# A change to a kernel

A Trainium2 kernel in raw Bass. Each change is traced through the code before it is run; then its result is given, and at the end why.

## The inputs

From the reference program:

~~~python
kernel_name = 'mk_flamingo_gated_d1_seqx_r4_b8c6f4'
~~~

The reference program's inputs, by name, type and shape:

~~~text
x: float32 [128, 128, 256]
ctx_1024: float32 [128, 128, 256]
g_xattn: float32 [1]
g_ffn: float32 [1]
L0_xattn_Wq: float32 [256, 256]
L0_xattn_bq: float32 [256]
L0_xattn_Wk: float32 [256, 256]
L0_xattn_bk: float32 [256]
L0_xattn_Wv: float32 [256, 256]
L0_xattn_bv: float32 [256]
L0_xattn_Wo: float32 [256, 256]
L0_xattn_bo: float32 [256]
L0_ffn_w_gate: float32 [1024, 256]
L0_ffn_w_up: float32 [1024, 256]
L0_ffn_w_down: float32 [256, 1024]
~~~

## The kernel

This version passes the check below.

~~~python
import concourse.bass as bass
from concourse import mybir
from contextlib import ExitStack
F32 = mybir.dt.float32
F32R = mybir.dt.float32r
F16 = mybir.dt.float16
BF16 = mybir.dt.bfloat16
ALU = mybir.AluOpType
ACT = mybir.ActivationFunctionType
AX = mybir.AxisListType
P = 128
BANK = 512
HI, LO = 0, 1
TERMS = ((HI, HI), (LO, HI), (HI, LO))
Q_STACK, K_STACK = (HI, LO, HI), (HI, HI, LO)
LN_EPS = 1e-5
QUANT_MIN = 1e-5
QMAX = 127.0
ROUND16 = 1536.0
ROUND32 = 12582912.0
MASKED = -1e30
def flamingo_block(nc, x, ctx_in, g_x, g_f, wq, bq, wk, bk, wv, bv, wo, bo, w_gate, w_up, w_down, out):
    N_SEQ, T, D = x.shape
    INNER = w_gate.shape[0]
    HEADS, HD = 16, D // 16
    DC = D // P
    IC = INNER // P
    HPC = P // HD
    VW = 32
    HALF = INNER // 2
    PAIR_HD = 2 * HD
    STACK = len(TERMS) * PAIR_HD
    HB = HEADS // (2 * DC)
    PAIRS = N_SEQ // 2
    assert T == P and DC == 2 and HALF == BANK and PAIRS > 6
    SCALE = float(HD) ** -0.5
    es = ExitStack()
    with es:
        def sb(name, shape, dt=F32):
            return es.enter_context(nc.sbuf_tensor(name, shape, dt))
        def sem(name):
            return es.enter_context(nc.semaphore(name))
        psum = es.enter_context(nc.psum_tensor("psum", [P, 8 * BANK], F32))
        def bank(b, n=1):
            return psum[:, b * BANK:(b + n) * BANK]
        ident = sb("ident", [P, P])
        ident16 = sb("ident16", [P, P], F16)
        ones = sb("ones", [P, P])
        ident_b = sb("ident_b", [P, P], BF16)
        causal = sb("causal", [P, P], BF16)
        minus_half = sb("minus_half", [P, 2])
        w_t = [sb(f"w_t{n}", [P, 2, DC, D], F32R) for n in range(4)]
        wg_t = sb("wg_t", [P, DC, INNER], F16)
        wu_t = sb("wu_t", [P, DC, INNER], F16)
        wd_t = sb("wd_t", [P, IC, D], F16)
        bq_c = sb("bq_c", [P, DC])
        bk_c = sb("bk_c", [P, DC])
        bv_c = sb("bv_c", [P, DC])
        bo_b = sb("bo_b", [P, D])
        bo_eff = sb("bo_eff", [P, D])
        gates = sb("gates", [P, 2])
        tgates = sb("tgates", [P, 2])
        wabs = sb("wabs", [P, 3])
        wmean = sb("wmean", [P, 3])
        wscale = sb("wscale", [P, 3])
        cst = sb("cst", [P, 4])
        x_in = sb("x_in", [P, 2, D])
        c_in = sb("c_in", [P, 2, D])
        xb = sb("xb", [P, 3, 2, D])
        xn = sb("xn", [P, 2, D])
        xn_t = sb("xn_t", [P, 2, DC, 2 * P], F32R)
        c_t = sb("c_t", [P, 2, DC, 2 * P], F32R)
        q_t = sb("q_t", [P, 2, DC, 2, P], F32R)
        k_t = sb("k_t", [P, 2, DC, 2, P], F32R)
        q_stk = [sb(f"q_stk{n}", [STACK, HB, DC, 2, P], F32R) for n in range(2)]
        k_stk = [sb(f"k_stk{n}", [STACK, 2, HB, DC, 2, P], F32R) for n in range(2)]
        v_sb = sb("v_sb", [P, 2, 2, HEADS, VW])
        o_t = sb("o_t", [P, 2, DC, P], F32R)
        row_max = sb("row_max", [P, HEADS])
        row_rcp = sb("row_rcp", [P, HEADS])
        x1 = sb("x1", [P, 2, D])
        xq_t = sb("xq_t", [P, DC, P], F16)
        st1 = sb("st1", [P, 2, 6])
        mv1 = sb("mv1", [P, 2, 2])
        ln1 = sb("ln1", [P, 2, 3])
        st2 = sb("st2", [P, 6])
        mv2 = sb("mv2", [P, 2])
        ln2 = sb("ln2", [P, 4])
        sm = sb("sm", [P, 2, 16])
        (X_MAX, X_SCALE, X_RCP, X_FACTOR, G_FACTOR, H_OWN, H_MAX, H_SCALE, H_RCP, H_FACTOR, Y_FACTOR) = range(11)
        def row(scales, parity, column):
            return scales[:, parity, column:column + 1]
        X_V = x.rearrange("(n s) t d -> n t s d", s=2)
        C_V = ctx_in.rearrange("(n s) t d -> n t s d", s=2)
        x_ld, c_ld = sem("x_ld"), sem("c_ld")
        w_in = [sem(f"w_in{n}") for n in range(4)]
        g_in = [sem(f"g_in{n}") for n in range(3)]
        b_in, gates_in = sem("b_in"), sem("gates_in")
        made = sem("made")
        zeroed, vz = sem("zeroed"), sem("vz")
        w_tr = sem("w_tr")
        w_hi = sem("w_hi")
        w_lo = sem("w_lo")
        tg_done = sem("tg_done")
        bvb_done = sem("bvb_done")
        wof_done = sem("wof_done")
        bo_mm = sem("bo_mm")
        dset = sem("dset")
        abs_done = sem("abs_done")
        abs_mm = sem("abs_mm")
        g_rnd, tern = sem("g_rnd"), sem("tern")
        g_tr = sem("g_tr")
        g_ev = sem("g_ev")
        setup = ExitStack()
        def tmp(name, shape, dt=F32):
            return setup.enter_context(nc.sbuf_tensor(name, shape, dt))
        zeros = tmp("zeros", [P, P])
        w_nat = tmp("w_nat", [P, 4, DC, D])
        wo_f = tmp("wo_f", [P, DC, D])
        g_nat = tmp("g_nat", [P, 3, 2 * INNER])
        g_tern = tmp("g_tern", [P, 3, 2 * INNER], F16)
        bv_b = tmp("bv_b", [P, DC, P])
        with nc.Block() as block:
            @block.sync
            def _(sp):
                for n, w in enumerate((wq, wk)):
                    rows = w.rearrange("(h c e) i -> c e h i", h=HB, c=DC)
                    for c in range(DC):
                        sp.dma_start(w_nat[:, n, c, :], rows[c]).then_inc(w_in[n], 16)
                for n, w in ((2, wv), (3, wo)):
                    sp.dma_start(w_nat[:, n], w.rearrange("(c p) i -> p c i", p=P)).then_inc(w_in[n], 32)
                for n, w in enumerate((w_gate, w_up)):
                    sp.dma_start(g_nat[:, n, :].rearrange("p (c i) -> p c i", i=D),
                                 w.rearrange("(c p) i -> p c i", p=P)).then_inc(g_in[n], 16)
                sp.dma_start(g_nat[:, 2, :].rearrange("p (c i) -> p c i", i=INNER),
                             w_down.rearrange("(c p) i -> p c i", p=P)).then_inc(g_in[2], 16)
                sp.dma_start(c_in[:, :, :], C_V[0]).then_inc(c_ld, 32)
                sp.dma_start(x_in[:, :, :], X_V[0]).then_inc(x_ld, 32)
            @block.scalar
            def _(act):
                for n, g in enumerate((g_x, g_f)):
                    act.dma_start(gates[:, n:n + 1], g.rearrange("(a d) -> a d", a=1).to_broadcast((P, 1))).then_inc(gates_in, 16)
                with nc.allow_non_contiguous_dma(reason="a few hundred bias values"):
                    for dst, src in ((bq_c, bq), (bk_c, bk)):
                        rows = src.rearrange("(h c e one) -> c e h one", h=HB, c=DC, one=1)
                        for c in range(DC):
                            act.dma_start(dst[:, c:c + 1], rows[c]).then_inc(b_in, 16)
                    act.dma_start(bv_c[:, :], bv.rearrange("(c p) -> p c", p=P)).then_inc(b_in, 16)
                act.dma_start(bo_b[:, :], bo.rearrange("(a d) -> a d", a=1).to_broadcast((P, D))).then_inc(b_in, 16)
                act.wait_ge(gates_in, 2 * 16)
                nc.scalar.activation(tgates[:, :], gates[:, :], ACT.Tanh).then_inc(tg_done, 1)
                act.wait_ge(tg_done, 1)
                for n in range(4):
                    act.wait_ge(w_tr, n + 1)
                    nc.scalar.activation(w_t[n][:, HI].rearrange("p c o -> p (c o)"), bank(n), ACT.Identity,
                                         scale=(SCALE, 1.0, 1.0, tgates[:, 0:1])[n]).then_inc(w_hi, 1)
                for n in range(3):
                    act.wait_ge(g_rnd, n + 1)
                    nc.scalar.activation(g_tern[:, n, :], g_nat[:, n, :], ACT.Copy, bias=-ROUND32).then_inc(tern, 1)
            @block.gpsimd
            def _(pool):
                nc.gpsimd.memset(ones[:, :], 1.0).then_inc(made, 1)
                pool.wait_ge(made, 1)
                nc.gpsimd.affine_select(out=ident[:, :], in_=ones[:, :], compare_op=ALU.is_equal, fill=0.0, base=0,
                                        pattern=[[1, P]], channel_multiplier=-1).then_inc(made, 1)
                pool.wait_ge(made, 2)
                nc.gpsimd.tensor_copy(ident16[:, :], ident[:, :]).then_inc(made, 1)
                nc.gpsimd.memset(minus_half[:, :], -0.5)
                nc.gpsimd.tensor_copy(ident_b[:, :], ident[:, :])
                nc.gpsimd.memset(zeros[:, :], 0.0).then_inc(zeroed, 1)
                pool.wait_ge(zeroed, 1)
                nc.gpsimd.affine_select(out=causal[:, :], in_=zeros[:, :], compare_op=ALU.is_ge, fill=MASKED, base=0,
                                        pattern=[[-1, P]], channel_multiplier=1)
                for n in range(2):
                    nc.gpsimd.memset(k_stk[n][:, :, :, :, :, :].bitcast(F32), 0.0)
                nc.gpsimd.memset(v_sb[:, :, :, :, HD:VW], 0.0).then_inc(vz, 1)
                pool.wait_ge(vz, 1)
                nc.gpsimd.memset(v_sb[:, :, :, :, HD:HD + 1], 1.0).then_inc(vz, 1)
                pool.wait_ge(vz, 2)
            @block.tensor
            def _(pe):
                pe.wait_ge(made, 3)
                for n in range(4):
                    pe.wait_ge(w_in[n], 32)
                    for ic in range(DC):
                        for oc in range(DC):
                            at = n * BANK + ic * D + oc * P
                            last = nc.tensor.transpose(psum[:, at:at + P], w_nat[:, n, oc, ic * P:(ic + 1) * P], ident[:, :])
                    last.then_inc(w_tr, 1)
                pe.wait_ge(abs_done, 3)
                nc.tensor.matmul(bank(5)[:, 0:3], ones[:, :], wabs[:, :], start=True, stop=True).then_inc(abs_mm, 1)
                pe.wait_ge(bvb_done, 1)
                pe.wait_ge(wof_done, 1)
                for ic in range(DC):
                    last = nc.tensor.matmul(bank(4)[:, 0:D], bv_b[:, ic, :], wo_f[:, ic, :], start=ic == 0, stop=ic == DC - 1)
                last.then_inc(bo_mm, 1)
                for n in range(3):
                    pe.wait_ge(tern, n + 1)
                    if n == 1:
                        pe.wait_ge(w_lo, 4)
                        pe.wait_ge(wof_done, 1)
                    b0 = (6, 0, 2)[n]
                    dst = bank(b0, 2).bitcast(F16)
                    for k in range(IC):
                        for c in range(DC):
                            if n < 2:
                                src, at = g_tern[:, n, k * D + c * P:k * D + (c + 1) * P], c * INNER + k * P
                            else:
                                src, at = g_tern[:, n, c * INNER + k * P:c * INNER + (k + 1) * P], k * D + c * P
                            last = nc.tensor.transpose(dst[:, at:at + P], src, ident16[:, :])
                    last.then_inc(g_tr, 1)
            @block.vector
            def _(dve):
                steps = [0]
                def link(ins):
                    steps[0] += 1
                    ins.then_inc(dset, 1)
                    dve.wait_ge(dset, steps[0])
                def sum_abs(n):
                    dve.wait_ge(g_in[n], 16)
                    nc.vector.tensor_reduce(out=wabs[:, n:n + 1], in_=g_nat[:, n, :], axis=AX.X, op=ALU.add,
                                            apply_absolute_value=True).then_inc(abs_done, 1)
                def low_part(n):
                    dve.wait_ge(w_hi, n + 1)
                    lo, hi = (w_t[n][:, part].rearrange("p c o -> p (c o)") for part in (LO, HI))
                    nc.vector.scalar_tensor_tensor(out=lo, in0=bank(n), scalar=(SCALE, 1.0, 1.0, tgates[:, 0:1])[n],
                                                   in1=hi.bitcast(F32), op0=ALU.mult, op1=ALU.subtract).then_inc(w_lo, 1)
                sum_abs(0)
                low_part(0)
                low_part(1)
                sum_abs(1)
                low_part(2)
                low_part(3)
                nc.vector.tensor_scalar(wo_f[:, :, :].rearrange("p c o -> p (c o)"), bank(3), tgates[:, 0:1], None,
                                        ALU.mult).then_inc(wof_done, 1)
                dve.wait_ge(b_in, 6 * 16)
                nc.vector.tensor_copy(bv_b[:, :, :], bv_c[:, :].unsqueeze(2).to_broadcast((P, DC, P))).then_inc(bvb_done, 1)
                sum_abs(2)
                dve.wait_ge(abs_mm, 1)
                link(nc.vector.tensor_scalar(wmean[:, :], bank(5)[:, 0:3], 1.0 / (INNER * D), QUANT_MIN, ALU.mult, ALU.max))
                link(nc.vector.reciprocal(wscale[:, :], wmean[:, :]))
                link(nc.vector.tensor_scalar(cst[:, 0:1], wmean[:, 0:1], 0.5 / QMAX, None, ALU.mult))
                link(nc.vector.tensor_scalar(cst[:, 1:2], cst[:, 0:1], wmean[:, 1:2], 1.0 / QMAX, ALU.mult, ALU.mult))
                link(nc.vector.tensor_scalar(cst[:, 2:3], wmean[:, 2:3], tgates[:, 1:2], 1.0 / QMAX, ALU.mult, ALU.mult))
                for n in range(3):
                    v = g_nat[:, n, :]
                    link(nc.vector.tensor_scalar(v, v, wscale[:, n:n + 1], 1.0, ALU.mult, ALU.min))
                    nc.vector.tensor_scalar(v, v, -1.0, ROUND32, ALU.max, ALU.add).then_inc(g_rnd, 1)
                nc.vector.tensor_scalar(bq_c[:, :], bq_c[:, :], SCALE, None, ALU.mult)
                dve.wait_ge(bo_mm, 1)
                nc.vector.scalar_tensor_tensor(out=bo_eff[:, :], in0=bo_b[:, :], scalar=tgates[:, 0:1],
                                               in1=bank(4)[:, 0:D], op0=ALU.mult, op1=ALU.add)
                for n, dst in enumerate((wg_t, wu_t, wd_t)):
                    dve.wait_ge(g_tr, n + 1)
                    nc.vector.tensor_copy(dst[:, :, :].rearrange("p a b -> p (a b)"),
                                          bank((6, 0, 2)[n], 2).bitcast(F16)).then_inc(g_ev, 1)
                dve.wait_ge(g_ev, 3)
        setup.close()
        x_f = sb("x_f", [P, DC * 2 * P])
        c_f = sb("c_f", [P, DC * 2 * P])
        q_f = sb("q_f", [P, DC * 2 * P])
        k_f = sb("k_f", [P, DC * 2 * P])
        s_low = sb("s_low", [P, HEADS, P])
        prob_t = sb("prob_t", [P, HEADS, P])
        o_raw = sb("o_raw", [P, 4 * P])
        o_n = sb("o_n", [P, D])
        xc = sb("xc", [P, D])
        xq = sb("xq", [P, D], F16)
        th = sb("th", [P, 2, HALF])
        gu = sb("gu", [P, 2, HALF])
        h = sb("h", [P, 2, HALF])
        hq = sb("hq", [P, INNER], F16)
        h_t = sb("h_t", [P, INNER], F16)
        y = sb("y", [P, 2, D])
        k_ld, q_ld = sem("k_ld"), sem("q_ld")
        y_st = [sem("y_st0"), sem("y_st1")]
        ctx_cp, k_cp, xn_cp, q_cp = sem("ctx_cp"), sem("k_cp"), sem("xn_cp"), sem("q_cp")
        ctx_tr, ctx_hi, ctx_lo = sem("ctx_tr"), sem("ctx_hi"), sem("ctx_lo")
        ln1_st = sem("ln1_st")
        ln1_ag = sem("ln1_ag")
        ln1_sm = sem("ln1_sm")
        ln1_rs = sem("ln1_rs")
        xn_ok = sem("xn_ok")
        xn_tr, xn_hi, xn_lo = sem("xn_tr"), sem("xn_hi"), sem("xn_lo")
        k_mm, k_hi, k_lo = sem("k_mm"), sem("k_hi"), sem("k_lo")
        q_mm, q_hi, q_lo = sem("q_mm"), sem("q_hi"), sem("q_lo")
        v_mm, v_ok = sem("v_mm"), sem("v_ok")
        xb_ok = sem("xb_ok")
        s_mm = [sem("s_mm0"), sem("s_mm1")]
        s_max = [sem("s_max0"), sem("s_max1")]
        s_sub = [sem("s_sub0"), sem("s_sub1")]
        p_tr = [sem("p_tr0"), sem("p_tr1")]
        p_ok = [sem("p_ok0"), sem("p_ok1")]
        pv_mm = [sem("pv_mm0"), sem("pv_mm1")]
        o_ok = sem("o_ok")
        on_tr, on_rc, on_ok = sem("on_tr"), sem("on_rc"), sem("on_ok")
        ot_tr, ot_hi, ot_lo = sem("ot_tr"), sem("ot_hi"), sem("ot_lo")
        xo_mm, x1_ok = sem("xo_mm"), sem("x1_ok")
        ln2_st, ln2_ag, ln2_sm, ln2_rs, xc_ok = sem("ln2_st"), sem("ln2_ag"), sem("ln2_sm"), sem("ln2_rs"), sem("xc_ok")
        x_max_ok, x_scale_ok, x_rcp_ok, x_factor_ok = sem("x_row_max"), sem("x_row_scale"), sem("x_row_rcp"), sem("x_row_factor")
        xq_ok, xq_tr, xqt_ok = sem("xq_ok"), sem("xq_tr"), sem("xqt_ok")
        gu_mm = [sem("gu_mm0"), sem("gu_mm1")]
        th_ok = [sem("th_ok0"), sem("th_ok1")]
        gu_ok = [sem("gu_ok0"), sem("gu_ok1")]
        h_ok = [sem("h_ok0"), sem("h_ok1")]
        gs_ok = sem("gs_ok")
        h_own_ok, h_max_ok, h_scale_ok, h_rcp_ok, h_factor_ok, y_factor_ok = (
            sem(n) for n in ("h_own", "h_row_max", "h_row_scale", "h_row_rcp", "h_row_factor", "y_factor"))
        hq_ok, h_tr, ht_ok = sem("hq_ok"), sem("h_tr"), sem("ht_ok")
        dn_mm, y_ok = sem("dn_mm"), sem("y_ok")
        S_B = [bank(0, 2), bank(2, 2)]
        GATE, UP = bank(4), bank(5)
        DOWN = bank(7)[:, 0:D]
        XQ16 = bank(4).bitcast(F16)
        T16 = bank(5).bitcast(F16)
        IN_T, B6, B7 = bank(4), bank(6), bank(7)
        OT_PS, XO_PS = bank(6)[:, 0:D], bank(7)[:, D:2 * D]
        def wait(eng, s, value):
            if not isinstance(value, int) or value > 0:
                eng.wait_ge(s, value)
        class Section:
            def __init__(self, i, s):
                t = 2 * i + s
                self.s, self.t, self.even = s, t, 2 * i
                self.proj = i + 1 + s
                self.projects = 0 <= self.proj < PAIRS
                self.more = 0 <= self.proj and self.proj + 1 < PAIRS
                self.spread = 0 <= i + 1 < PAIRS
                self.norm = s == 1 and 0 <= i + 2 < PAIRS
                self.attn = 0 <= t < N_SEQ
                self.outp = 1 <= t <= N_SEQ
                self.ffn = 2 <= t < N_SEQ + 2
                self.down = 3 <= t < N_SEQ + 3
                self.ahead = 0 <= t + 1 < N_SEQ
            def tile(self, back):
                return self.t + 1 - back
            def pair(self, back):
                return 2 * (self.proj + 1 - back)
        def walk(eng, body):
            for i in range(-2, PAIRS + 2):
                for s in range(2):
                    body(Section(i, s))
        with nc.Block() as block:
            @block.sync
            def _(sp):
                def load_x(c):
                    sp.wait_ge(xn_ok, c.pair(0))
                    sp.wait_ge(xb_ok, c.pair(0))
                    sp.dma_start(x_in[:, :, :], X_V[c.proj + 1]).then_inc(x_ld, 32)
                def load_ctx(c):
                    sp.wait_ge(ctx_tr, c.pair(0))
                    sp.dma_start(c_in[:, :, :], C_V[c.proj + 1]).then_inc(c_ld, 32)
                def spread_k(c):
                    p = c.even // 2 + 1
                    sp.wait_ge(k_hi, 2 * p + 2)
                    sp.wait_ge(k_lo, 2 * p + 2)
                    wait(sp, s_mm[1], 2 * p - 2)
                    for n, part in enumerate(K_STACK):
                        for a in range(2):
                            at = n * PAIR_HD + a * HD
                            sp.dma_start(k_stk[p % 2][at:at + HD, a].rearrange("e h c s k -> e h (c s k)").bitcast(F32),
                                         k_t[64 * a:64 * a + 64, part].rearrange("p c s k -> p (c s k)").bitcast(F32)
                                         ).then_inc(k_ld, 16)
                def spread_q(c):
                    p = c.even // 2 + 1
                    sp.wait_ge(q_hi, 2 * p + 2)
                    sp.wait_ge(q_lo, 2 * p + 2)
                    wait(sp, s_mm[1], 2 * p - 2)
                    for n, part in enumerate(Q_STACK):
                        sp.dma_start(q_stk[p % 2][n * PAIR_HD:(n + 1) * PAIR_HD].rearrange("e h c s q -> e h (c s q)").bitcast(F32),
                                     q_t[:, part].rearrange("p c s q -> p (c s q)").bitcast(F32)).then_inc(q_ld, 16)
                def store(c):
                    sp.wait_ge(y_ok, c.tile(3))
                    sp.dma_start(out[c.t - 3], y[:, 1 - c.s, :]).then_inc(y_st[1 - c.s], 32)
                def body(c):
                    if c.spread:
                        if c.s == 0:
                            spread_k(c)
                        else:
                            spread_q(c)
                    if c.s == 1 and c.more:
                        load_ctx(c)
                    if c.down:
                        store(c)
                    if c.s == 0 and c.more:
                        load_x(c)
                walk(sp, body)
                for s in range(2):
                    sp.wait_ge(y_st[s], 32 * PAIRS)
            @block.tensor
            def _(pe):
                def scores(t, half):
                    p, s = t // 2, t % 2
                    wait(pe, p_ok[half], t)
                    for b in range(2):
                        nc.tensor.matmul(S_B[half][:, b * BANK:(b + 1) * BANK], ident_b[:, :],
                                         causal[:, :].unsqueeze(1).to_broadcast((P, 4, P)),
                                         start=True, stop=False, skip_group_check=True)
                    pe.wait_ge(k_ld, 6 * 16 * (p + 1))
                    pe.wait_ge(q_ld, 3 * 16 * (p + 1))
                    for g in range(4):
                        h, c = (4 * half + g) // DC, g % DC
                        last = nc.tensor.matmul(S_B[half][:, 2 * g * P:(2 * g + 2) * P], q_stk[p % 2][:, h, c, s, :],
                                                k_stk[p % 2][:, :, h, c, s, :],
                                                start=False, stop=g % 2 == 1, skip_group_check=True)
                    last.then_inc(s_mm[half], 1)
                def shifted_t(c, half):
                    pe.wait_ge(s_sub[half], c.tile(0))
                    for n in range(HPC):
                        last = nc.tensor.transpose(S_B[half][:, n * P:(n + 1) * P], s_low[:, HPC * half + n, :], ident[:, :])
                    last.then_inc(p_tr[half], 1)
                def values(c, half):
                    if half == 0:
                        pe.wait_ge(v_ok, c.even + 2)
                        if c.projects:
                            pe.wait_ge(q_cp if c.s == 0 else k_cp, c.pair(0))
                    pe.wait_ge(p_ok[half], c.tile(0))
                    for n in range(HPC * half, HPC * (half + 1)):
                        g, j = n // 4, n % 4
                        last = nc.tensor.matmul(B6[VW * j:VW * (j + 1), g * P:(g + 1) * P], v_sb[:, (c.t // 2) % 2, c.s, n, :],
                                                prob_t[:, n, :], start=True, stop=True)
                    last.then_inc(pv_mm[half], 1)
                def out_natural(c):
                    pe.wait_ge(o_ok, c.tile(1))
                    for g in range(4):
                        last = nc.tensor.transpose(B6[:, g * P:(g + 1) * P], o_raw[:, g * P:(g + 1) * P], ident[:, :])
                    last.then_inc(on_tr, 1)
                def out_t(c):
                    pe.wait_ge(on_ok, c.tile(1))
                    for ic in range(DC):
                        last = nc.tensor.transpose(OT_PS[:, ic * P:(ic + 1) * P], o_n[:, ic * P:(ic + 1) * P], ident[:, :])
                    last.then_inc(ot_tr, 1)
                def out_proj(c):
                    pe.wait_ge(ot_hi, c.tile(1))
                    pe.wait_ge(ot_lo, c.tile(1))
                    wait(pe, y_ok, c.tile(3))
                    n = 0
                    for ic in range(DC):
                        for a, w in TERMS:
                            last = nc.tensor.matmul(XO_PS, o_t[:, a, ic, :], w_t[3][:, w, ic, :],
                                                    start=n == 0, stop=n == 3 * DC - 1)
                            n += 1
                    last.then_inc(xo_mm, 1)
                def inputs_t(c):
                    if c.s == 1:
                        pe.wait_ge(c_ld, 16 * c.pair(0))
                        src, done = c_in, ctx_tr
                    else:
                        pe.wait_ge(xn_ok, c.pair(0))
                        src, done = xn, xn_tr
                    if c.ffn:
                        pe.wait_ge(xqt_ok, c.tile(2))
                    for ic in range(DC):
                        for s in range(2):
                            at = ic * 2 * P + s * P
                            last = nc.tensor.transpose(IN_T[:, at:at + P], src[:, s, ic * P:(ic + 1) * P], ident[:, :])
                    last.then_inc(done, 2)
                def project_qk(c):
                    src, n_w, done = (c_t, 1, k_mm) if c.s == 1 else (xn_t, 0, q_mm)
                    for s_ in (ctx_hi, ctx_lo) if c.s == 1 else (xn_hi, xn_lo):
                        pe.wait_ge(s_, c.pair(0))
                    if c.outp:
                        pe.wait_ge(ot_lo, c.tile(1))
                    for oc in range(DC):
                        n = 0
                        for ic in range(DC):
                            for a, w in TERMS:
                                last = nc.tensor.matmul(B6[:, oc * 2 * P:(oc + 1) * 2 * P],
                                                        w_t[n_w][:, w, ic, oc * P:(oc + 1) * P], src[:, a, ic, :],
                                                        start=n == 0, stop=n == 3 * DC - 1)
                                n += 1
                    last.then_inc(done, 2)
                def project_v(c):
                    if c.outp:
                        pe.wait_ge(x1_ok, c.tile(1))
                    for s in range(2):
                        n = 0
                        for ic in range(DC):
                            for a, w in TERMS:
                                last = nc.tensor.matmul(B7[:, s * D:(s + 1) * D], c_t[:, a, ic, s * P:(s + 1) * P],
                                                        w_t[2][:, w, ic, :], start=n == 0, stop=n == 3 * DC - 1)
                                n += 1
                    last.then_inc(v_mm, 2)
                def gate_up(c, half):
                    if half == 0:
                        pe.wait_ge(xqt_ok, c.tile(2))
                        wait(pe, ht_ok, c.tile(3))
                        if c.projects:
                            pe.wait_ge(ctx_cp if c.s == 1 else xn_cp, c.pair(0))
                    else:
                        pe.wait_ge(h_ok[0], c.tile(2))
                    for dst, w in ((GATE, wg_t), (UP, wu_t)):
                        for ic in range(DC):
                            last = nc.tensor.matmul(dst, xq_t[:, ic, :], w[:, ic, half * HALF:(half + 1) * HALF],
                                                    start=ic == 0, stop=ic == DC - 1)
                    last.then_inc(gu_mm[half], 1)
                def hidden_t(c):
                    pe.wait_ge(hq_ok, c.tile(3))
                    for k in range(IC):
                        last = nc.tensor.transpose(T16[:, k * P:(k + 1) * P], hq[:, k * P:(k + 1) * P], ident16[:, :])
                    last.then_inc(h_tr, 1)
                def down(c):
                    pe.wait_ge(ht_ok, c.tile(3))
                    pe.wait_ge(x1_ok, min(c.tile(2), N_SEQ))
                    if c.s == 1 and c.spread:
                        pe.wait_ge(v_ok, c.even + 4)
                    for k in range(IC):
                        last = nc.tensor.matmul(DOWN, h_t[:, k * P:(k + 1) * P], wd_t[:, k, :], start=k == 0, stop=k == IC - 1)
                    last.then_inc(dn_mm, 1)
                def quant_t(c):
                    pe.wait_ge(xq_ok, c.tile(2))
                    wait(pe, h_ok[1], c.tile(3))
                    for ic in range(DC):
                        last = nc.tensor.transpose(XQ16[:, ic * P:(ic + 1) * P], xq[:, ic * P:(ic + 1) * P], ident16[:, :])
                    last.then_inc(xq_tr, 1)
                def body(c):
                    if c.ffn:
                        quant_t(c)
                    if c.attn:
                        scores(c.t, 1)
                    if c.projects:
                        inputs_t(c)
                    if c.outp:
                        out_natural(c)
                    if c.down:
                        hidden_t(c)
                    if c.outp:
                        out_t(c)
                    if c.down:
                        down(c)
                    if c.ffn:
                        gate_up(c, 0)
                    if c.outp:
                        out_proj(c)
                    if c.projects:
                        project_qk(c)
                    if c.attn:
                        shifted_t(c, 0)
                        shifted_t(c, 1)
                    if c.ffn:
                        gate_up(c, 1)
                    if c.projects and c.s == 0:
                        project_v(c)
                    if c.ahead:
                        scores(c.t + 1, 0)
                    if c.attn:
                        values(c, 0)
                        values(c, 1)
                walk(pe, body)
            @block.scalar
            def _(act):
                def shift(c):
                    act.wait_ge(s_max[1], c.tile(0))
                    wait(act, p_tr[1], c.tile(1))
                    for n in range(HPC):
                        last = nc.scalar.activation(s_low[:, HPC + n, :], S_B[1][:, n * P:(n + 1) * P], ACT.Identity,
                                                    bias=row_max[:, HPC + n:HPC + n + 1])
                    last.then_inc(s_sub[1], 1)
                def exp(c, half):
                    act.wait_ge(p_tr[half], c.tile(0))
                    wait(act, pv_mm[half], c.tile(1))
                    nc.scalar.activation(prob_t[:, HPC * half:HPC * (half + 1), :].rearrange("p h k -> p (h k)"),
                                         S_B[half], ACT.Exp).then_inc(p_ok[half], 1)
                def tanh(c, half):
                    act.wait_ge(gu_mm[half], c.tile(2))
                    if half == 0:
                        act.wait_ge(gs_ok, c.tile(2))
                    wait(act, gu_ok[half], c.tile(3))
                    nc.scalar.activation(th[:, half, :], GATE, ACT.Tanh, scale=row(sm, c.s, G_FACTOR)).then_inc(th_ok[half], 1)
                def out_t(c):
                    act.wait_ge(ot_tr, c.tile(1))
                    nc.scalar.copy(o_t[:, HI].rearrange("p c q -> p (c q)"), OT_PS).then_inc(ot_hi, 1)
                def inputs_t(c):
                    read, dst, free, done = (ctx_tr, c_f, ctx_lo, ctx_cp) if c.s == 1 else (xn_tr, x_f, xn_lo, xn_cp)
                    act.wait_ge(read, c.pair(0))
                    wait(act, free, c.pair(1))
                    nc.scalar.copy(dst[:, :], IN_T).then_inc(done, 2)
                def project_qk(c):
                    read, dst, bias, free, done = (k_mm, k_f, bk_c, k_lo, k_cp) if c.s == 1 else (q_mm, q_f, bq_c, q_lo, q_cp)
                    act.wait_ge(read, c.pair(0))
                    wait(act, free, c.pair(1))
                    for oc in range(DC):
                        cols = slice(oc * 2 * P, (oc + 1) * 2 * P)
                        nc.scalar.activation(dst[:, cols], B6[:, cols], ACT.Identity, bias=bias[:, oc:oc + 1]).then_inc(done, 1)
                def hidden_t(c):
                    act.wait_ge(h_tr, c.tile(3))
                    nc.scalar.activation(h_t[:, :], T16, ACT.Copy, bias=-ROUND16).then_inc(ht_ok, 1)
                def values(c):
                    act.wait_ge(pv_mm[1], c.tile(0))
                    wait(act, on_tr, c.tile(1))
                    nc.scalar.copy(o_raw[:, :], B6).then_inc(o_ok, 1)
                def project_v(c):
                    act.wait_ge(v_mm, c.pair(0))
                    wait(act, pv_mm[1], 2 * c.proj - 2)
                    nc.scalar.copy(v_sb[:, c.proj % 2, :, :, 0:HD].rearrange("p s h d -> p (s h) d"),
                                   B7.rearrange("p (a d) -> p a d", d=HD)).then_inc(v_ok, 2)
                def quant_t(c):
                    act.wait_ge(xq_tr, c.tile(2))
                    nc.scalar.activation(xq_t[:, :, :].rearrange("p c t -> p (c t)"), XQ16[:, 0:D], ACT.Copy,
                                         bias=-ROUND16).then_inc(xqt_ok, 1)
                def body(c):
                    if c.ffn:
                        quant_t(c)
                    if c.projects:
                        inputs_t(c)
                    if c.down:
                        hidden_t(c)
                    if c.outp:
                        out_t(c)
                    if c.attn:
                        shift(c)
                    if c.ffn:
                        tanh(c, 0)
                    if c.projects:
                        project_qk(c)
                    if c.attn:
                        exp(c, 0)
                    if c.ffn:
                        tanh(c, 1)
                    if c.attn:
                        exp(c, 1)
                    if c.projects and c.s == 0:
                        project_v(c)
                    if c.attn:
                        values(c)
                walk(act, body)
            @block.vector
            def _(dve):
                def top(c, half):
                    dve.wait_ge(s_mm[half], c.tile(0))
                    wait(dve, s_sub[half], c.tile(1))
                    nc.vector.tensor_reduce(out=row_max[:, HPC * half:HPC * (half + 1)],
                                            in_=S_B[half].rearrange("p (h k) -> p h k", k=P), axis=AX.X,
                                            op=ALU.max, negate=True).then_inc(s_max[half], 1)
                def shift(c):
                    dve.wait_ge(s_max[0], c.tile(0))
                    wait(dve, p_tr[0], c.tile(1))
                    nc.vector.tensor_tensor(s_low[:, 0:HPC, :], S_B[0].rearrange("p (h k) -> p h k", k=P),
                                            row_max[:, 0:HPC].unsqueeze(2).to_broadcast((P, HPC, P)), ALU.add).then_inc(s_sub[0], 1)
                def out_natural(c):
                    dve.wait_ge(on_tr, c.tile(1))
                    on = B6.rearrange("p (h w) -> p h w", w=VW)
                    nc.vector.reciprocal(row_rcp[:, :], on[:, :, HD]).then_inc(on_rc, 1)
                    dve.wait_ge(on_rc, c.tile(1))
                    wait(dve, ot_tr, c.tile(2))
                    nc.vector.tensor_tensor(o_n[:, :].rearrange("p (h d) -> p h d", d=HD), on[:, :, 0:HD],
                                            row_rcp[:, :].unsqueeze(2).to_broadcast((P, HEADS, HD)), ALU.mult).then_inc(on_ok, 1)
                def gated(c, half):
                    dve.wait_ge(th_ok[half], c.tile(2))
                    wait(dve, h_ok[half], c.tile(3))
                    nc.vector.scalar_tensor_tensor(out=gu[:, half, :], in0=th[:, half, :], scalar=1.0, in1=UP,
                                                   op0=ALU.add, op1=ALU.mult).then_inc(gu_ok[half], 1)
                    dve.wait_ge(gu_ok[half], c.tile(2))
                    wait(dve, hq_ok, c.tile(3))
                    nc.vector.tensor_tensor(h[:, half, :], gu[:, half, :], GATE, ALU.mult).then_inc(h_ok[half], 1)
                def out_t(c):
                    dve.wait_ge(ot_hi, c.tile(1))
                    nc.vector.tensor_tensor(o_t[:, LO].rearrange("p c q -> p (c q)"), OT_PS,
                                            o_t[:, HI].rearrange("p c q -> p (c q)").bitcast(F32), ALU.subtract).then_inc(ot_lo, 1)
                def residual(c):
                    t = 1 - c.s
                    dve.wait_ge(xo_mm, c.tile(1))
                    dve.wait_ge(xb_ok, c.even + 2 * c.s)
                    wait(dve, y_ok, c.tile(3))
                    nc.vector.tensor_tensor(x1[:, t, :], XO_PS, xb[:, (c.t - 1) // 2 % 3, t, :], ALU.add).then_inc(x1_ok, 1)
                    dve.wait_ge(x1_ok, c.tile(1))
                    nc.vector.bn_stats(out=st2[:, :], in_=x1[:, t, :]).then_inc(ln2_st, 1)
                    dve.wait_ge(ln2_st, c.tile(1))
                    wait(dve, ln2_rs, c.tile(2))
                    nc.vector.bn_aggr(out=mv2[:, :], in_=st2[:, :]).then_inc(ln2_ag, 1)
                    dve.wait_ge(ln2_ag, c.tile(1))
                    nc.vector.tensor_scalar(ln2[:, 0:1], mv2[:, 0:1], -1.0, None, ALU.mult)
                    nc.vector.tensor_scalar(ln2[:, 1:2], mv2[:, 1:2], LN_EPS, None, ALU.add).then_inc(ln2_sm, 1)
                def row_scales(c):
                    t = 1 - c.s
                    dve.wait_ge(xc_ok, c.tile(1))
                    dve.wait_ge(ln2_rs, c.tile(1))
                    nc.vector.tensor_reduce(out=row(sm, t, X_MAX), in_=xc[:, :], axis=AX.X, op=ALU.max,
                                            apply_absolute_value=True).then_inc(x_max_ok, 1)
                    dve.wait_ge(x_max_ok, c.tile(1))
                    wait(dve, h_own_ok, c.tile(3))
                    nc.vector.tensor_scalar(row(sm, t, X_SCALE), row(sm, t, X_MAX), ln2[:, 2:3], QUANT_MIN,
                                            ALU.mult, ALU.max).then_inc(x_scale_ok, 1)
                    dve.wait_ge(x_scale_ok, c.tile(1))
                    nc.vector.reciprocal(row(sm, t, X_RCP), row(sm, t, X_SCALE)).then_inc(x_rcp_ok, 1)
                    dve.wait_ge(x_rcp_ok, c.tile(1))
                    nc.vector.tensor_scalar(row(sm, t, X_FACTOR), row(sm, t, X_RCP), ln2[:, 2:3], QMAX,
                                            ALU.mult, ALU.mult).then_inc(x_factor_ok, 1)
                def hidden_scales(c):
                    t = c.s
                    dve.wait_ge(h_ok[1], c.tile(2))
                    nc.vector.tensor_reduce(out=row(sm, t, H_MAX), in_=h[:, :, :].rearrange("p a b -> p (a b)"), axis=AX.X, op=ALU.max,
                                            apply_absolute_value=True).then_inc(h_max_ok, 1)
                    dve.wait_ge(h_own_ok, c.tile(2))
                    dve.wait_ge(h_max_ok, c.tile(2))
                    wait(dve, y_factor_ok, c.tile(4))
                    nc.vector.tensor_scalar(row(sm, t, H_SCALE), row(sm, t, H_MAX), row(sm, t, H_OWN), QUANT_MIN,
                                            ALU.mult, ALU.max).then_inc(h_scale_ok, 1)
                    dve.wait_ge(h_scale_ok, c.tile(2))
                    nc.vector.reciprocal(row(sm, t, H_RCP), row(sm, t, H_SCALE)).then_inc(h_rcp_ok, 1)
                    dve.wait_ge(h_rcp_ok, c.tile(2))
                    nc.vector.tensor_scalar(row(sm, t, H_FACTOR), row(sm, t, H_RCP), row(sm, t, H_OWN), QMAX,
                                            ALU.mult, ALU.mult).then_inc(h_factor_ok, 1)
                def result(c):
                    t = 1 - c.s
                    dve.wait_ge(dn_mm, c.tile(3))
                    dve.wait_ge(y_factor_ok, c.tile(3))
                    wait(dve, y_st[t], 32 * ((c.t - 3) // 2))
                    nc.vector.scalar_tensor_tensor(out=y[:, t, :], in0=DOWN, scalar=row(sm, t, Y_FACTOR), in1=x1[:, t, :],
                                                   op0=ALU.mult, op1=ALU.add).then_inc(y_ok, 1)
                def norm_stats(c):
                    dve.wait_ge(x_ld, 16 * c.pair(0))
                    wait(dve, ln1_ag, c.pair(1))
                    for s in range(2):
                        nc.vector.bn_stats(out=st1[:, s, :], in_=x_in[:, s, :]).then_inc(ln1_st, 1)
                def first_norm(c):
                    wait(dve, xn_ok, c.pair(1))
                    dve.wait_ge(ln1_st, c.pair(0))
                    for s in range(2):
                        nc.vector.bn_aggr(out=mv1[:, s, :], in_=st1[:, s, :]).then_inc(ln1_ag, 1)
                    dve.wait_ge(ln1_ag, c.pair(0))
                    nc.vector.tensor_scalar(ln1[:, :, 0], mv1[:, :, 0], -1.0, None, ALU.mult)
                    nc.vector.tensor_scalar(ln1[:, :, 1], mv1[:, :, 1], LN_EPS, None, ALU.add).then_inc(ln1_sm, 2)
                def body(c):
                    if c.attn:
                        top(c, 0)
                        shift(c)
                    if c.outp:
                        out_natural(c)
                    if c.attn:
                        top(c, 1)
                    if c.norm:
                        norm_stats(c)
                    if c.outp:
                        out_t(c)
                    if c.down:
                        result(c)
                    if c.outp:
                        residual(c)
                    if c.ffn:
                        gated(c, 0)
                    if c.norm:
                        first_norm(c)
                    if c.outp:
                        row_scales(c)
                    if c.ffn:
                        gated(c, 1)
                        hidden_scales(c)
                walk(dve, body)
            @block.gpsimd
            def _(pool):
                def add_bias(c):
                    pool.wait_ge(x_ld, 16 * c.pair(0))
                    wait(pool, x1_ok, 2 * c.proj - 4)
                    for s in range(2):
                        nc.gpsimd.tensor_tensor(xb[:, c.proj % 3, s, :], x_in[:, s, :], bo_eff[:, :], ALU.add).then_inc(xb_ok, 1)
                def first_norm(c):
                    pool.wait_ge(ln1_sm, c.pair(0))
                    nc.gpsimd.tensor_tensor(ln1[:, :, 2], ln1[:, :, 1], minus_half[:, :], ALU.pow).then_inc(ln1_rs, 2)
                    pool.wait_ge(ln1_rs, c.pair(0))
                    wait(pool, xn_tr, c.pair(1))
                    for s in range(2):
                        nc.gpsimd.tensor_scalar(xn[:, s, :], x_in[:, s, :], ln1[:, s, 0:1], ln1[:, s, 2:3],
                                                ALU.add, ALU.mult).then_inc(xn_ok, 1)
                def centre(c):
                    t = 1 - c.s
                    pool.wait_ge(ln2_sm, c.tile(1))
                    wait(pool, x_factor_ok, c.tile(2))
                    nc.gpsimd.tensor_scalar(xc[:, :], x1[:, t, :], ln2[:, 0:1], 1.0, ALU.add, ALU.mult).then_inc(xc_ok, 1)
                    nc.gpsimd.tensor_tensor(ln2[:, 2:3], ln2[:, 1:2], minus_half[:, 0:1], ALU.pow).then_inc(ln2_rs, 1)
                def quantise(c):
                    t = 1 - c.s
                    pool.wait_ge(x_factor_ok, c.tile(1))
                    wait(pool, xq_tr, c.tile(2))
                    nc.gpsimd.tensor_scalar(xq[:, :], xc[:, :], row(sm, t, X_FACTOR), ROUND16, ALU.mult, ALU.add).then_inc(xq_ok, 1)
                    pool.wait_ge(x_scale_ok, c.tile(1))
                    wait(pool, th_ok[1], c.tile(3))
                    wait(pool, h_factor_ok, c.tile(3))
                    nc.gpsimd.tensor_scalar(row(sm, t, G_FACTOR), row(sm, t, X_SCALE), cst[:, 0:1], 1.0,
                                            ALU.mult, ALU.mult).then_inc(gs_ok, 1)
                    nc.gpsimd.tensor_scalar(row(sm, t, H_OWN), row(sm, t, X_SCALE), row(sm, t, X_SCALE), cst[:, 1:2],
                                            ALU.mult, ALU.mult).then_inc(h_own_ok, 1)
                def quantise_hidden(c):
                    pool.wait_ge(h_factor_ok, c.tile(2))
                    wait(pool, h_tr, c.tile(3))
                    nc.gpsimd.tensor_scalar(hq[:, :], h[:, :, :].rearrange("p a b -> p (a b)"), row(sm, c.s, H_FACTOR), ROUND16,
                                            ALU.mult, ALU.add).then_inc(hq_ok, 1)
                    wait(pool, y_ok, c.tile(4))
                    nc.gpsimd.tensor_scalar(row(sm, c.s, Y_FACTOR), row(sm, c.s, H_SCALE), cst[:, 2:3], 1.0,
                                            ALU.mult, ALU.mult).then_inc(y_factor_ok, 1)
                def split(whole, parts, hi_ok, lo_ok, c):
                    hi, lo = parts
                    nc.gpsimd.tensor_scalar(hi, whole, 1.0, 0.0, ALU.mult, ALU.add).then_inc(hi_ok, 2)
                    pool.wait_ge(hi_ok, c.pair(0))
                    nc.gpsimd.tensor_tensor(lo, whole, hi.bitcast(F32), ALU.subtract).then_inc(lo_ok, 2)
                def split_inputs(c):
                    if c.s == 1:
                        pool.wait_ge(ctx_cp, c.pair(0))
                        wait(pool, v_mm, c.pair(1))
                        whole, dst, hi_ok, lo_ok = c_f, c_t, ctx_hi, ctx_lo
                    else:
                        pool.wait_ge(xn_cp, c.pair(0))
                        whole, dst, hi_ok, lo_ok = x_f, xn_t, xn_hi, xn_lo
                    split(whole[:, :], [dst[:, n].rearrange("p c q -> p (c q)") for n in (HI, LO)], hi_ok, lo_ok, c)
                def split_qk(c):
                    if c.s == 1:
                        pool.wait_ge(k_cp, c.pair(0))
                        wait(pool, k_ld, 6 * 16 * c.proj)
                        whole, dst, hi_ok, lo_ok = k_f, k_t, k_hi, k_lo
                    else:
                        pool.wait_ge(q_cp, c.pair(0))
                        wait(pool, q_ld, 3 * 16 * c.proj)
                        whole, dst, hi_ok, lo_ok = q_f, q_t, q_hi, q_lo
                    split(whole[:, :], [dst[:, n].rearrange("p c s q -> p (c s q)") for n in (HI, LO)], hi_ok, lo_ok, c)
                def body(c):
                    if c.projects:
                        split_inputs(c)
                    if c.outp:
                        centre(c)
                    if c.norm:
                        first_norm(c)
                    if c.projects and c.s == 0:
                        add_bias(c)
                    if c.outp:
                        quantise(c)
                    if c.ffn:
                        quantise_hidden(c)
                    if c.projects:
                        split_qk(c)
                walk(pool, body)
_INS = ['x', 'ctx_1024', 'g_xattn', 'g_ffn', 'L0_xattn_Wq', 'L0_xattn_bq', 'L0_xattn_Wk', 'L0_xattn_bk', 'L0_xattn_Wv',
        'L0_xattn_bv', 'L0_xattn_Wo', 'L0_xattn_bo', 'L0_ffn_w_gate', 'L0_ffn_w_up', 'L0_ffn_w_down']
def kernel(**inputs):
    import numpy as np
    import concourse.bacc as bacc
    from concourse.bass_utils import run_bass_kernel_spmd as run
    nc = bacc.Bacc("TRN2", target_bir_lowering=False, num_devices=1)
    arrays, args = {}, []
    for name in _INS:
        a = np.ascontiguousarray(inputs[name])
        arrays[f"in_{name}"] = a
        args.append(nc.dram_tensor(f"in_{name}", a.shape, mybir.dt.from_np(a.dtype), kind="ExternalInput").ap())
    out = nc.dram_tensor("out", inputs["x"].shape, F32, kind="ExternalOutput").ap()
    flamingo_block(nc, *args, out)
    r = run(nc, [arrays], core_ids=[0])
    return r.results[0]["out"]
~~~

## The check

Each version is built for the chip and then run in the instruction-level simulator with its race detector on. The run must end, and the outputs must be finite and agree with the reference within bounds. A version can fail by a data race, a semaphore race, a deadlock, NaN or inf, wrong values, a read of memory that it has not written, or a refusal by the build. The simulator fills memory that was never written with NaN and refuses most reads of bytes that still belong to an earlier tile. The race detector takes semaphore waits and drains, with what follows from them, as order. Queue order serves between TensorE's matmuls and transposes, except in the row-tile case below; on another engine it does not order a compute instruction's write after an earlier compute instruction's read, whatever the distance. It also counts as data races, when nothing orders them, two engines on one PSUM bank and 32-partition quadrant, reads included; two matmuls from different row tiles of one tiling mode into one bank and quadrant; and two Pool instructions in which different Q7 cores both read or both write the same 16 partitions, the cores being counted from each operand's start partition. A wait on an engine's compute instruction covers its earlier compute instructions. Most reads of SBUF or PSUM bytes last written under another tensor's name are refused, padding included.

## Change 1, to the kernel above

~~~diff
--- before.py
+++ after.py
@@ -28,6 +28,7 @@
     HPC = P // HD
     VW = 32
     HALF = INNER // 2
+    KB = P // 2
     PAIR_HD = 2 * HD
     STACK = len(TERMS) * PAIR_HD
     HB = HEADS // (2 * DC)
@@ -46,8 +47,8 @@
         ident = sb("ident", [P, P])
         ident16 = sb("ident16", [P, P], F16)
         ones = sb("ones", [P, P])
-        ident_b = sb("ident_b", [P, P], BF16)
-        causal = sb("causal", [P, P], BF16)
+        late_q = sb("late_q", [P, P], BF16)
+        causal = sb("causal", [P, KB], BF16)
         minus_half = sb("minus_half", [P, 2])
         w_t = [sb(f"w_t{n}", [P, 2, DC, D], F32R) for n in range(4)]
         wg_t = sb("wg_t", [P, DC, INNER], F16)
@@ -97,7 +98,7 @@
         g_in = [sem(f"g_in{n}") for n in range(3)]
         b_in, gates_in = sem("b_in"), sem("gates_in")
         made = sem("made")
-        zeroed, vz = sem("zeroed"), sem("vz")
+        zeroed, masks, vz = sem("zeroed"), sem("masks"), sem("vz")
         w_tr = sem("w_tr")
         w_hi = sem("w_hi")
         w_lo = sem("w_lo")
@@ -116,6 +117,8 @@
             return setup.enter_context(nc.sbuf_tensor(name, shape, dt))
         zeros = tmp("zeros", [P, P])
         w_nat = tmp("w_nat", [P, 4, DC, D])
+        past_0 = tmp("past_0", [P, KB])
+        past_1 = tmp("past_1", [P, KB])
         wo_f = tmp("wo_f", [P, DC, D])
         g_nat = tmp("g_nat", [P, 3, 2 * INNER])
         g_tern = tmp("g_tern", [P, 3, 2 * INNER], F16)
@@ -166,11 +169,20 @@
                 pool.wait_ge(made, 2)
                 nc.gpsimd.tensor_copy(ident16[:, :], ident[:, :]).then_inc(made, 1)
                 nc.gpsimd.memset(minus_half[:, :], -0.5)
-                nc.gpsimd.tensor_copy(ident_b[:, :], ident[:, :])
                 nc.gpsimd.memset(zeros[:, :], 0.0).then_inc(zeroed, 1)
                 pool.wait_ge(zeroed, 1)
-                nc.gpsimd.affine_select(out=causal[:, :], in_=zeros[:, :], compare_op=ALU.is_ge, fill=MASKED, base=0,
-                                        pattern=[[-1, P]], channel_multiplier=1)
+                for n in range(2):
+                    cols = slice(KB * n, KB * (n + 1))
+                    nc.gpsimd.affine_select(out=late_q[:, cols], in_=ident[:, cols], compare_op=ALU.is_ge, fill=1.0 - n,
+                                            base=P - 2, pattern=[[0, KB]], channel_multiplier=-1)
+                    nc.gpsimd.affine_select(out=(past_0, past_1)[n][:, :], in_=zeros[:, 0:KB], compare_op=ALU.is_ge,
+                                            fill=MASKED, base=-KB * n, pattern=[[-1, KB]],
+                                            channel_multiplier=1).then_inc(masks, 1)
+                pool.wait_ge(masks, 2)
+                nc.gpsimd.tensor_copy(past_0[KB:P, :], past_1[KB:P, :]).then_inc(masks, 1)
+                pool.wait_ge(masks, 3)
+                nc.gpsimd.affine_select(out=causal[:, :], in_=past_0[:, :], compare_op=ALU.is_ge, fill=MASKED,
+                                        base=P - 2, pattern=[[0, KB]], channel_multiplier=-1)
                 for n in range(2):
                     nc.gpsimd.memset(k_stk[n][:, :, :, :, :, :].bitcast(F32), 0.0)
                 nc.gpsimd.memset(v_sb[:, :, :, :, HD:VW], 0.0).then_inc(vz, 1)
@@ -392,10 +404,12 @@
                 def scores(t, half):
                     p, s = t // 2, t % 2
                     wait(pe, p_ok[half], t)
-                    for b in range(2):
-                        nc.tensor.matmul(S_B[half][:, b * BANK:(b + 1) * BANK], ident_b[:, :],
-                                         causal[:, :].unsqueeze(1).to_broadcast((P, 4, P)),
-                                         start=True, stop=False, skip_group_check=True)
+                    for n, (j, b) in enumerate(((0, 0), (1, 1), (1, 0), (0, 1))):
+                        rows = slice(KB * j, KB * (j + 1))
+                        dst = S_B[half][:, b * BANK:(b + 1) * BANK].rearrange("p (h k) -> p h k", k=P)
+                        nc.tensor.matmul(dst[:, :, KB * j:KB * (j + 1)], late_q[rows, :],
+                                         causal[rows, :].unsqueeze(1).to_broadcast((KB, 4, KB)),
+                                         start=n < 2, stop=False, skip_group_check=True)
                     pe.wait_ge(k_ld, 6 * 16 * (p + 1))
                     pe.wait_ge(q_ld, 3 * 16 * (p + 1))
                     for g in range(4):
~~~

### Trace

1. The hunks, in order.
 - `KB = P // 2` is 64.
 - `ident_b` (bf16, [128,128]) becomes `late_q`, same shape. `causal` shrinks from [P, 128] to [P, 64] bf16.
 - A new semaphore `masks` joins `zeroed` and `vz`.
 - Setup temporaries `past_0` and `past_1` are added, [P, 64] fp32.
 - Pool: the copy into `ident_b` and the single `affine_select` into `causal` become two selects into `late_q`, two into `past_0`/`past_1`, one copy on partitions 64..127 and one select into `causal`.
 - TensorE `scores`: two K=128 mask matmuls, one per bank, become four K=64 matmuls. Their (j, b) order is (0,0), (1,1), (1,0), (0,1), into banks 0/1 for half 0 and banks 2/3 for half 1.

2. Space. `past_0` and `past_1` add 512 bytes per partition in setup, and `causal` gives back 128. Persistent tensors come to roughly 115 to 125 KiB and each phase's own tensors to roughly 48 KiB, far below 208 KiB. One more semaphore is small beside the 256 on the core, of which some are reserved.

3. Values of `late_q`. The select tests `P - 2 - p >= 0`, that is 126 - p >= 0, with a zero step on columns. Rows 0..126 keep `ident`. Row 127 is filled with `1.0 - n`: 1.0 in columns 0..63 (n=0) and 0.0 in columns 64..127 (n=1). So late_q[127,127] is 0. `ident` is complete, because `pool.wait_ge(made, 2)` precedes the selects.

4. Values of `causal`. `past_0` is 0 where p - k >= 0, else -1e30. `past_1` is 0 where p - 64 - k >= 0, else -1e30. The copy puts `past_1` rows 64..127 over `past_0` rows 64..127. The last select keeps rows 0..126 and fills row 127 with -1e30. Is that row's fill wrong for q=127, which may see every key? It is tested through the matmul.
 - j=0 contracts rows 0..63. For q=5, column k gets causal[5,k], which is 0 for k<=5 and -1e30 after. For q>=64 all weights are 0, so the result is 0: every early key is allowed.
 - j=1 contracts rows 64..127. For q=5 only row 127 has weight 1, giving -1e30 in all 64 columns: late keys are masked. For q=100 the result is causal[100,k], which is 0 for k<=36, meaning key 64+k<=100. For q=127 all weights are 0, so all late keys are allowed.
 The algebra matches the old mask. The products 0 * -1e30 are finite zeros.

5. Pool order. Could the offset copy race, since cores are counted from each operand's start partition? It starts at 64, so the cores serving its partitions differ from those that serve 64..127 in the full-height selects. `pool.wait_ge(masks, 2)` follows the increments on both past selects, and a wait covers earlier Pool instructions, so both `late_q` selects are covered as well. The copy raises `masks` to 3, and `pool.wait_ge(masks, 3)` stands before the select into `causal`. Only Pool increments `masks`, and the third increment is issued after the wait for 2, so no wait can be met by a different increment. Later, `pool.wait_ge(vz, 1)` covers the last select before the block ends. This suspicion closes.

6. First readers. `late_q` and `causal` are read only in the second block, after the first block has ended. All 128 columns of `late_q` and all 64 of `causal` are written, on all partitions. The bytes of the setup temporaries pass to main-phase tensors such as `x_f` or `s_low`, whose written regions cover their reads: `nc.scalar.copy(dst[:, :], IN_T)` fills `x_f`, and the two shifts fill `s_low`. Nothing unwritten is found here.

7. Operand legality of the new matmuls. The stationary operand is `late_q[rows, :]`, [64,128] bf16. The moving operand is [64,4,64] bf16 with a zero step over four heads. The output is [128,4,64] fp32 with head stride 128, inside one 2 KiB bank. Start partitions 0 and 64 are permitted tile rows. The count is 256 columns, under 512.

8. Written-bits. In bank 0 the (0,0) matmul has start=True: it clears the bank's bits and sets columns 0..63 of each head. (1,0) has start=False and meets clear bits on columns 64..127, so it overwrites. Bank 1 does the same with (1,1) first, then (0,1). `start=n < 2` gives exactly one clear per bank. The four score matmuls then add onto set bits everywhere. If the four run in issue order, the values are right.

9. Does anything guarantee that order? The row tile follows the operands' start partition in SBUF, as the Trainium skill's TensorE page says. With K=64, j=0 uses array rows 0..63 and j=1 uses rows 64..127: two row tiles of one tiling mode. The output starts at partition 0 and covers all 128, so every matmul touches all four quadrants.
 For t=0, half=0:
 - n=0: row tile 0 writes bank 0.
 - n=1: row tile 64 writes bank 1.
 - n=2: row tile 64 writes bank 0.
 - n=3: row tile 0 writes bank 1.
 n=0 and n=2 write bank 0 from different row tiles. n=1 and n=3 do so in bank 1. Their columns are disjoint, but the conflict is counted by bank and quadrant.

10. Could a semaphore or a chain separate n=0 from n=2? The loop holds no `then_inc` and no wait. `wait(pe, p_ok[half], t)` stands before it, and with t=0 emits nothing; `pe.wait_ge(k_ld, ...)` comes after the fourth. The interleaving gives queue order only inside a row tile: n=1 before n=2 on tile 64, n=0 before n=3 on tile 0. Neither links n=0 to n=2 or n=1 to n=3. The TensorE page does report matmuls starting and finishing in program order, but the Trainium skill's PSUM page says that two TensorE writes from different row tiles of one tiling mode into one bank and quadrant raise the collision error, and that software must synchronise them. The check likewise excludes queue order across row tiles. The suspicion stays open and becomes the finding.

11. Remaining places. The score matmuls use K=96 from partition 0, so they are not a row tile of the 64-row mode. `values` uses K=128 with column tiles, unchanged. Vector reads of the banks still wait on `s_mm`, incremented by the last score matmul. `p_ok` still guards reuse. No cycle of waits is added.

12. Weighing. Mask algebra, Pool ordering, bits and space all hold. The one fault is the unordered pair of row tiles in a bank. It is present on the first `scores` call of every schedule, before any output exists. The forecast is a data race of the PSUM bank kind.

Verdict before the run: it fails with a data race (chance of passing: 6 in 100).

### Result

The version failed with a data race.

~~~text
PsumBankConflict: PSUM bank conflict (core 0): PE WRITE(psum) and the earlier PE WRITE(psum) both use PSUM bank 0, partitions 0-31, and nothing orders them: the earlier instruction is PE instruction #128 and engine PE is only synchronized with PE instructions through #115. PSUM collision: two Tensor Engine matmuls from different row tiles (stationary operands at SBUF partitions 0 and 64, tiling mode 64x128) write the same PSUM bank quadrant (partitions 0-127 and 0-127) without ordering. The PE array runs different row tiles of one tiling mode concurrently; on trn2 this is NRT error 1004 (PSUM_COLLISION) at 4 or more fp32 columns per matmul and silently wrong sums at 1-2 columns.
Prior Instruction I-1872 :  PE Matmult out=[dt.float32@psum_set:[[4096, 128], [128, 4], [1, 64]]] in=[dt.bfloat16@causal_set:[[64, 64], [0, 4], [1, 64]], dt.bfloat16@late_q_set:[[128, 64], [1, 128]]] start_tensor_calc=True stop_tensor_calc=False tile_size=(64, 128) tile_position=(0, 0) 
Current Instruction I-1874 :  PE Matmult out=[dt.float32@psum_set+64:[[4096, 128], [128, 4], [1, 64]]] in=[dt.bfloat16@causal_set+4096:[[64, 64], [0, 4], [1, 64]], dt.bfloat16@late_q_set+8192:[[128, 64], [1, 128]]] start_tensor_calc=False stop_tensor_calc=False tile_size=(64, 128) tile_position=(64, 0) 
~~~

## Trying a fix

Steps 9 and 10 found it: instruction #128 (I-1872, tile (0, 0)) and I-1874 (tile (64, 0)) are n=0 and n=2 in bank 0. The repair tried here orders n=2 and n=3 after n=0 and n=1; one completion wait between the pairs serves both banks.

~~~diff
--- before.py
+++ after.py
@@ -321,4 +321,5 @@
         hq_ok, h_tr, ht_ok = sem("hq_ok"), sem("h_tr"), sem("ht_ok")
         dn_mm, y_ok = sem("dn_mm"), sem("y_ok")
+        mask_mm = sem("mask_mm")
         S_B = [bank(0, 2), bank(2, 2)]
         GATE, UP = bank(4), bank(5)
@@ -408,7 +409,10 @@
                         rows = slice(KB * j, KB * (j + 1))
                         dst = S_B[half][:, b * BANK:(b + 1) * BANK].rearrange("p (h k) -> p h k", k=P)
-                        nc.tensor.matmul(dst[:, :, KB * j:KB * (j + 1)], late_q[rows, :],
+                        last = nc.tensor.matmul(dst[:, :, KB * j:KB * (j + 1)], late_q[rows, :],
                                          causal[rows, :].unsqueeze(1).to_broadcast((KB, 4, KB)),
                                          start=n < 2, stop=False, skip_group_check=True)
+                        if n == 1:
+                            last.then_inc(mask_mm, 1)
+                            pe.wait_ge(mask_mm, 2 * t + half + 1)
                     pe.wait_ge(k_ld, 6 * 16 * (p + 1))
                     pe.wait_ge(q_ld, 3 * 16 * (p + 1))
~~~

The increment on n=1 covers n=0 too, so the wait orders both cross-tile pairs. Calls run (0,0), (0,1), (1,0), (1,1) in (t, half), which makes the count `2 * t + half + 1`; each later increment is issued after the previous wait. Reuse by a later tile is ordered through `p_ok`. The new risks are a wrong count or a fault hidden behind the first, for instance between the 64-row mask matmuls and the K=96 scores; both look small. Chance of passing: 91 in 100.

The patched version passed the check.

The run confirms that one wait orders both pairs: `last.then_inc(mask_mm, 1)` on n=1 covers n=0, and n=2 and n=3 are issued after `2 * t + half + 1` is reached. The fault is cured with the change whole, though the patched version was not run on a chip. Given up is overlap between the first two mask matmuls and the last two. No other matmul in the printed code runs in the 64-row mode.

## Why change 1 failed

The PSUM page of the Trainium skill gives the rule: different row tiles of one tiling mode may not write one bank and quadrant without synchronisation, and disjoint columns do not help. Before the change each bank got one mask matmul over all 128 rows of `ident_b`, so no second row tile of that mode existed.

A chip would be harmed too where the two writes overlap in time: each matmul writes 256 columns, and the PSUM page measured error 1004 at 4 or more.

The trace in hindsight. The forecast was right. Steps 9 and 10 decided it and hold: they name the very pair reported. Step 6 rests on a guess about placement, "such as `x_f` or `s_low`", since no addresses are printed. Step 2 recounts well: about 120 KiB persistent, 48 KiB for setup and 46.5 KiB for the main phase. The failing run settles the doubt in step 10: the TensorE page's program order does not serve the check as order between row tiles. That run stopped before it could test the mask algebra or the written-bits. The patched version leaves both and the Pool lines as they were, and its pass bears them out within the check's bounds. No second fault showed.

To carry over. When a TensorE matmul is split along its contraction rows into row tiles, list for each PSUM bank and quadrant which row tiles write it. Where two row tiles of one tiling mode do, require order between their writes, by a semaphore wait or a drain or what follows from them, even where the columns are disjoint.
